# A change to a kernel

A Trainium2 kernel in raw Bass. Each change is traced through the code before it is run; then its result is given, and at the end why.

## The inputs

From the reference program:

~~~python
kernel_name = 'mk_prb_d1_jaxref_r4_a5697a'
_drawn_inputs = setup_inputs
def setup_inputs(seed: int=0):
    np.random.seed(seed)
    _w = jnp.asarray
    def _L0_attn_setup():
        import jax, jax.numpy as jnp
        import numpy as np
        DIM = 256
        B, N = (8, 1024)
        EPS = 1e-06
        key = jax.random.key(seed)
        k1, k2, k3, k4 = jax.random.split(key, 4)
        x = jax.random.normal(k1, (B, N, DIM), dtype=jnp.float32)
        s = 1.0 / np.sqrt(DIM)
        W_qkv = jax.random.uniform(k2, (3 * DIM, DIM), jnp.float32, -s, s)
        W_out = jax.random.uniform(k3, (DIM, DIM), jnp.float32, -s, s)
        b_out = jax.random.uniform(k4, (DIM,), jnp.float32, -s, s)
        return {'x': x, 'W_qkv': W_qkv, 'W_out': W_out, 'b_out': b_out}
    _L0_attn_in = _L0_attn_setup()
    def _L0_ffn_setup():
        import jax, jax.numpy as jnp
        import numpy as np
        B, T, C = (2, 128, 256)
        I = 1024
        E = 8
        K = 2
        key = jax.random.key(seed)
        ks = jax.random.split(key, 8)
        s = 0.02
        return {'x': jax.random.normal(ks[0], (B, T, C), jnp.float32), 'Wr1': jax.random.normal(ks[1], (C, C // 4), jnp.float32) * s, 'br1': jnp.zeros((C // 4,), jnp.float32), 'Wr2': jax.random.normal(ks[2], (C // 4, E), jnp.float32) * s, 'br2': jnp.zeros((E,), jnp.float32), 'Ws1': jax.random.normal(ks[3], (C, I), jnp.float32) * s, 'bs1': jnp.zeros((I,), jnp.float32), 'Ws2': jax.random.normal(ks[4], (I, C), jnp.float32) * s, 'bs2': jnp.zeros((C,), jnp.float32), 'We1': jax.random.normal(ks[5], (E, C, I), jnp.float32) * s, 'be1': jnp.zeros((E, I), jnp.float32), 'We2': jax.random.normal(ks[6], (E, I, C), jnp.float32) * s, 'be2': jnp.zeros((E, C), jnp.float32)}
    _L0_ffn_in = _L0_ffn_setup()
    _d = {'L0_attn_x': _L0_attn_in['x'], 'L0_attn_W_qkv': _L0_attn_in['W_qkv'], 'L0_attn_W_out': _L0_attn_in['W_out'], 'L0_attn_b_out': _L0_attn_in['b_out'], 'L0_ffn_Wr1': _L0_ffn_in['Wr1'], 'L0_ffn_br1': _L0_ffn_in['br1'], 'L0_ffn_Wr2': _L0_ffn_in['Wr2'], 'L0_ffn_br2': _L0_ffn_in['br2'], 'L0_ffn_Ws1': _L0_ffn_in['Ws1'], 'L0_ffn_bs1': _L0_ffn_in['bs1'], 'L0_ffn_Ws2': _L0_ffn_in['Ws2'], 'L0_ffn_bs2': _L0_ffn_in['bs2'], 'L0_ffn_We1': _L0_ffn_in['We1'], 'L0_ffn_be1': _L0_ffn_in['be1'], 'L0_ffn_We2': _L0_ffn_in['We2'], 'L0_ffn_be2': _L0_ffn_in['be2']}
    _x0 = _d['L0_attn_x']
    _d['L0_attn_x'] = jax.random.normal(jax.random.fold_in(jax.random.key(seed), 1), (8, 512, 256), dtype=_x0.dtype)
    del _x0
    return _d
def setup_inputs(seed=0):
    import zlib
    import numpy as np
    out = dict(_drawn_inputs(seed))
    spreads = {'L0_ffn_br1': (0.0, 0.1),
     'L0_ffn_br2': (0.0, 0.1),
     'L0_ffn_bs1': (0.0, 0.1),
     'L0_ffn_bs2': (0.0, 0.1),
     'L0_ffn_be1': (0.0, 0.35),
     'L0_ffn_be2': (0.0, 0.1)}
    factors = {'L0_attn_W_qkv': 3.697, 'L0_attn_W_out': 3.624}
    for name, (base, spread) in spreads.items():
        noise = np.random.default_rng([zlib.crc32(name.encode()), seed]).standard_normal(out[name].shape)
        drawn = base * np.exp(spread * noise) if base else spread * noise
        out[name] = jnp.asarray(drawn.astype(out[name].dtype))
    for name, factor in factors.items():
        out[name] = (out[name] * factor).astype(out[name].dtype)
    return out
~~~

## The kernel

This version passes the check below. Parts that the changes do not touch are left out, as marked.

~~~python
import concourse.bass as bass
from concourse import mybir
from contextlib import ExitStack
P = 128
ROWS, C, I, E = 4096, 256, 1024, 8
NB, SEQ = 8, 512
TB = SEQ // P
NG = ROWS // P
HID = C // 4
TILE = 256
NT = (2 * ROWS + E * (TILE - 1)) // TILE
NS = ROWS // TILE
N1 = NS // 2
N2 = N1 + NT
NALL = NT + NS
COLS = NT * 2
CHUNK = 1024
CE = 4
NCH = (E + 1) * CE
CH_OPEN = NCH - 2 * N1
SCR = 24
S_X, S_W, S_Q, S_KV, S_H = 256.0, 256.0, 64.0, 0.125, 64.0
LN_EPS, EPS = 1e-5, 1e-6
THREE = ((0, 0), (0, 1), (1, 0))
def build_program(nc, x, wts, wa, wr, br1, wr2, br2, b1, b2, bo, out):
    f32, f16, i32 = mybir.dt.float32, mybir.dt.float16, mybir.dt.int32
    ALU, ACT, AX = mybir.AluOpType, mybir.ActivationFunctionType, mybir.AxisListType
    ds = bass.ds
    SC = S_Q / (S_X * S_W)
    rows_d = nc.dram_tensor("rows_scratch", (ROWS, 2 * C), f16).ap()
    base_d = nc.dram_tensor("base_scratch", (ROWS, C), f32).ap()
# ... lines 32 to 36 left out
    base_s = base_d.rearrange("(b p u h) c -> u b p (h c)", b=NB, u=2, h=2)
    out_s = out.rearrange("(b p u h) c -> u b p (h c)", b=NB, u=2, h=2)
    ys_v = ys_d.rearrange("(j p h) c -> j p (h c)", p=P, h=2)
    ctx = ExitStack()
    with ctx:
        def sem(name):
            return ctx.enter_context(nc.semaphore(name))
        def sem2(name):
            return [sem(name + "_even"), sem(name + "_odd")]
        def sb(stack, name, shape, dt):
            return stack.enter_context(nc.sbuf_tensor(name, shape, dt))
        Wt = sb(ctx, "expert_weights", [P, NCH, 2, CHUNK], f16)
        stage = sb(ctx, "weight_stage", [P, 2, CHUNK], f32)
        xg = sb(ctx, "tile_rows", [P, 2, 2, 2 * C], f16)
        xt = sb(ctx, "tile_rows_T", [P, 2, 4, TILE], f16)
        list_i = sb(ctx, "list_rows", [P, COLS], i32)
        pos_i = sb(ctx, "places", [P, NG * 2], i32)
        wc = sb(ctx, "gate_weights", [P, NG, 2], f32)
        et = sb(ctx, "tile_experts", [1, 3, NT + 1], i32)
        b1s = sb(ctx, "b1_columns", [P, (E + 1) * 8], f32)
# ... lines 57 to 60 left out
        xT = sb(pa, "normed_T", [P, 2, 2, 2, SEQ], f16)
# ... lines 62 to 80 left out
        sd = sb(pa, "std", [P, 2, TB], f32)
        nw = sb(pa, "newton", [P, 4, TB], f32)
# ... lines 83 to 94 stand in the diff
        def carve(shape, dt, parts=P):
            n = 1
# ... lines 97 to 111 left out
        L = carve([NG, E], f32)
        tm = carve([NT * E], f32)
        tb = carve([NG, E], f32)
        M1, M2 = carve([NG, E], f32), carve([NG, E], f32)
        cx = carve([NG + 1, E], f16)
# ... lines 117 to 120 left out
        oh = carve([4 * TB, P + COLS], f16)
        prow, pcol = carve([NG * 2], f32), carve([NG * 2], f32)
        iota_p, iota_c = carve([P], f16), carve([COLS], f16)
        tok = carve([NG], f32)
        list_f = carve([COLS], f32)
        sm = carve([12, NG], f32)
        cum = carve([4, 2 * E], f32)
# ... lines 128 to 133 stand in the diff
        cmp_j = tm[0:1, 0:NT * E].rearrange("p (j e) -> p j e", e=E)
        bank = [ctx.enter_context(nc.psum_tensor(f"bank{i}", [P, 512], f32)) for i in range(8)]
        Q_B = (0, 1)
        KV_B = (2, 3)
# ... lines 138 to 140 left out
        UP_B = (2, 3, 5, 6)
        Y_B = (4, 7)
        def bank16(i):
            return bank[i][:, :].bitcast(f16)
        consts_up, small_in, b2_in, bsum_done = sem("consts_up"), sem("small_in"), sem("b2_in"), sem("bsum_done")
        w_in, wo_in, w_hi, w_lo = sem2("weight_loaded"), sem2("opening_weight_loaded"), sem("weight_hi_done"), sem("weight_lo_done")
        wr_hi, wr_lo = sem("router_weight_hi"), sem("router_weight_lo")
        x_in, xo_in, rows_st, base_st = sem2("x_loaded"), sem2("x_again_loaded"), sem2("rows_stored"), sem2("base_stored")
        stats_d, aggr_d, var_d, sd_d = sem("bn_stats_done"), sem("mean_var_step"), sem("var_done"), sem("std_done")
        nw_d, xn_d, xhi_d, xlo_d = sem("newton_step"), sem("normed_done"), sem("normed_hi_done"), sem("normed_lo_done")
        tr_d, xth_d, xtl_d = sem("transposed"), sem("xT_hi_done"), sem("xT_lo_done")
        hid_d, r_d, lg_ps, lg_d = sem("router_hidden_done"), sem("router_relu_done"), sem("logits_product"), sem("logits_done")
        q_ps, qr_d, q_hi, q_lo = sem("q_product"), sem("q_relu_done"), sem("q_hi_done"), sem("q_lo_done")
        kv_ps, kr_d, kv_hi, kv_lo = sem("kv_product"), sem("k_relu_done"), sem("kv_hi_done"), sem("kv_lo_done")
        kt_ps, kt_hi, kt_lo = sem("kvT_product"), sem("kvT_hi_done"), sem("kvT_lo_done")
# ... lines 156 to 162 stand in the diff
        up_ps, h_d, h_hi, h_lo = sem("up_product"), sem("silu_done"), sem("hidden_hi_done"), sem("hidden_lo_done")
        y_ps, y_ev, y_st = sem("down_product"), sem("down_evacuated"), sem2("y_stored")
        bs_in, bs_d = sem2("base_rows_in"), sem("base_added")
        idy_d, yg_in, cb, cb_d = sem2("gather_places_done"), sem2("expert_rows_in"), sem("combine_step"), sem("combined")
        lt_in, lt, lt_d, lt_st = sem2("late_base_in"), sem("late_step"), sem("late_combined"), sem2("late_stored")
        block = ctx.enter_context(nc.Block())
        def chunk_of(c, part):
            return Wt[:, ds(c, 1), part, :].rearrange("p a n -> p (a n)")
        @block.sync
        def _(sp):
            def batch(v, b):
                return v[ds(b, 1)].rearrange("a p n -> (a p) n")
            def shared(v, g, u):
                return v[u, ds(g, 1)].rearrange("a p n -> (a p) n")
# ... lines 177 to 218 left out
            def chunks(J):
                for i in range(2):
                    sp.wait_ge(w_lo, J * 2 + (CH_OPEN + 1 + i))
                    sp.dma_start(stage[:, i, :], wts[ds(J * 2 + (CH_OPEN + i), 1)].rearrange("a p n -> (a p) n")).then_inc(wo_in[i], 16)
            def opening(g, q, ahead, chunks_ahead=True):
                J = g * 2 + q
# ... lines 225 to 231 stand in the diff
                if chunks_ahead:
                    chunks(J + 1)
                sp.wait_ge(bs_d, J + 3)
# ... lines 235 to 241 left out
            def y_out(g, q):
                j = g * 2 + q
                sp.wait_ge(y_ev, j + (N1 + 3))
                sp.dma_start(ys_v[ds(j, 1)].rearrange("a p n -> (a p) n"), ysb[:, q, :]).then_inc(y_st[q], 16)
            with sp.Fori(0, NT // 2) as g:
                for q in range(2):
# ... lines 248 to 254 stand in the diff
            for u in range(2):
                sp.wait_ge(y_st[u], (N1 // 2 + 1) * 16)
# ... lines 257 to 259 left out
            def closing(g, u, ahead):
                i = g * 2 + u
                sp.wait_ge(cb_d, i + 3)
                sp.dma_start(shared(out_s, g + N1 // 2, u), ysb[:, 1 - u, :]).then_inc(y_st[1 - u], 16)
                if ahead:
                    base_load(g + 1, u)
                sp.wait_ge(lt_d, i + 3)
                sp.dma_start(shared(out_s, g, u), stage[:, u, 0:2 * C]).then_inc(lt_st[u], 16)
                if ahead:
                    sp.wait_ge(lt_st[u], g * 16 + 16)
                    late_load(g + 1, u)
# ... lines 271 to 280 left out
        def _(pool):
            for q in range(2):
                pool.dma_start(stage[:, q, :], wa[q]).then_inc(w_in[q], 16)
            for q in range(2):
                pool.sem_inc(rows_st[q], 16)
                pool.sem_inc(y_st[q], 16)
# ... lines 287 to 294 stand in the diff
            pool.memset(cx[:, NG, :], 0.0)
# ... lines 296 to 351 left out
            def closing(g, u, ahead):
                expert_rows(g, u, 0)
                expert_rows(g, u, 1)
                if ahead:
                    shared_rows(g + 1 + u, 1 - u)
# ... lines 357 to 364 left out
        def _(act):
            A = nc.scalar.activation
            def split_hi(q, turn, dst, loaded=w_in):
                act.wait_ge(loaded[q], turn * 16 + 16)
                A(dst, stage[:, q, :], ACT.Copy, scale=S_W).then_inc(w_hi, 1)
# ... lines 370 to 376 left out
            def xT_hi(b, q):
                act.wait_ge(tr_d, b * 2 + 1)
                A(xT[:, q, 0, :, :].rearrange("p c n -> p (c n)"), bank16(KV_B[0]), ACT.Copy).then_inc(xth_d, 1)
# ... lines 380 to 385 stand in the diff
                act.wait_ge(qr_d, b * 2 + h + 1)
                A(qs[:, 0, h, :], qr[:, h, :], ACT.Copy, bias=EPS * S_Q).then_inc(q_hi, 1)
            def kv_part(b, t):
                act.wait_ge(kv_ps, b * 4 + t + 1)
                A(kr[:, t % 2, :], bank[KV_B[t % 2]][:, 0:C], ACT.Relu, scale=SC).then_inc(kr_d, 1)
                A(vs[:, 0, t, :], bank[KV_B[t % 2]][:, C:2 * C], ACT.Copy, scale=SC)
                act.wait_ge(kr_d, b * 4 + t + 1)
                A(ks[:, 0, t, :], kr[:, t % 2, :], ACT.Copy, bias=EPS * S_Q).then_inc(kv_hi, 1)
            def kvT_hi(b):
                act.wait_ge(kt_ps, b + 1)
                A(kvT[:, 0, :, :], bank[KT_B][:, :].rearrange("p (h d) -> p h d", h=2), ACT.Copy,
                  scale=S_KV / (S_Q * S_Q)).then_inc(kt_hi, 1)
            def kvo_hi(b):
                act.wait_ge(ko_ps, b + 1)
# ... lines 400 to 422 stand in the diff
            A(Wr[:, 0, :, :], Wrf[:, :, :], ACT.Copy, scale=S_W).then_inc(wr_hi, 1)
            x_hi(0, 0, 0)
            std(1, 1)
# ... lines 426 to 456 stand in the diff
            act.wait_ge(dif_d, 2)
            A(sm[:, 5, :], sm[:, 4, :], ACT.Exp).then_inc(rexp, 1)
# ... lines 459 to 489 stand in the diff
            steps = [0]
            def link(ins):
                steps[0] += 1
                ins.then_inc(chain, 1)
                dve.wait_ge(chain, steps[0])
# ... lines 495 to 498 left out
            def chunk(b, i):
                c = b * 2 + i
                split_lo(c + 2, i % 2, chunk_of(c, 0), chunk_of(c, 1))
# ... lines 502 to 533 left out
                ins.then_inc(xn_d, 1)
# ... lines 535 to 543 stand in the diff
                                br2s.rearrange("p (a e) -> p a e", a=1).to_broadcast([P, TB, E]), ALU.add).then_inc(lg_d, 1)
            def q_part(b, h):
                dve.wait_ge(q_hi, b * 2 + h + 1)
                V.scalar_tensor_tensor(out=qs[:, 1, h, :], in0=qr[:, h, :], scalar=EPS * S_Q, in1=qs[:, 0, h, :],
                                       op0=ALU.add, op1=ALU.subtract).then_inc(q_lo, 1)
            def kv_part(b, t):
                dve.wait_ge(kv_hi, b * 4 + t + 1)
                V.scalar_tensor_tensor(out=vs[:, 1, t, :], in0=bank[KV_B[t % 2]][:, C:2 * C], scalar=SC, in1=vs[:, 0, t, :],
                                       op0=ALU.mult, op1=ALU.subtract)
                V.scalar_tensor_tensor(out=ks[:, 1, t, :], in0=kr[:, t % 2, :], scalar=EPS * S_Q, in1=ks[:, 0, t, :],
                                       op0=ALU.add, op1=ALU.subtract).then_inc(kv_lo, 1)
# ... lines 555 to 559 left out
            def kvo_lo(b):
                dve.wait_ge(ko_hi, b + 1)
                for h in range(2):
# ... lines 563 to 571 stand in the diff
                    dve.wait_ge(den_d, b * 4 + t + 1)
                    V.reciprocal(zz[:, 1, t:t + 1], zz[:, 0, t:t + 1]).then_inc(z_d, 1)
                    dve.wait_ge(z_d, b * 4 + t + 1)
                    V.scalar_tensor_tensor(out=xo[:, q, t * C:(t + 1) * C], in0=num[:, 0:C], scalar=zz[:, 1, t:t + 1],
                                           in1=xo[:, q, t * C:(t + 1) * C], op0=ALU.mult, op1=ALU.add).then_inc(n_d, 1)
            def batch(b, q, g):
# ... lines 578 to 596 stand in the diff
            V.scalar_tensor_tensor(out=Wr[:, 1, :, :], in0=Wrf[:, :, :], scalar=S_W, in1=Wr[:, 0, :, :],
                                   op0=ALU.mult, op1=ALU.subtract).then_inc(wr_lo, 1)
            x_lo(0, 0)
            stats(1, 1, 0)
# ... lines 601 to 613 stand in the diff
                for q in range(2):
# ... lines 615 to 668 stand in the diff
                    link(V.tensor_tensor(cum[:, d, E:2 * E], cum[:, s, E:2 * E], cum[:, s, E - k:2 * E - k], ALU.add))
                link(V.tensor_tensor(cmp_j, iota_j,
                                     cum[0:1, 0, E:2 * E].rearrange("p (a e) -> p a e", a=1).to_broadcast([1, NT, E]), ALU.is_ge))
                link(V.tensor_reduce(ej[:, 0, :], cmp_j, AX.X, ALU.add))
# ... lines 673 to 679 stand in the diff
                    link(V.tensor_tensor(ta, mask, tb, ALU.mult))
# ... lines 681 to 684 left out
                link(V.tensor_scalar(pint[:, 2, :], pos_i[:, :], 1, None, ALU.bitwise_and))
# ... lines 686 to 710 stand in the diff
                V.scalar_tensor_tensor(out=ysb[:, q, :].rearrange("p (h c) -> p h c", h=2),
# ... lines 712 to 752 stand in the diff
            opening(N1 // 2 - 1, 1, chunks_after=False)
# ... lines 754 to 760 stand in the diff
                for q in range(2):
# ... lines 762 to 767 left out
            def closing(g, u, ahead):
# ... lines 769 to 780 stand in the diff
                    ins = weigh(ysb[:, q, h * C:(h + 1) * C], 0, i * 4 + 4 * N1, 0, h)
# ... lines 782 to 792 left out
                for h in range(2):
                    ins = weigh(stage[:, u, h * C:(h + 1) * C], 1, i * 4, 1, h)
# ... lines 795 to 803 stand in the diff
            cam = [(c, a, m) for c in range(2) for a, m in THREE]
# ... lines 805 to 818 left out
            def router_logits(b):
                pe.wait_ge(r_d, b + 1)
# ... lines 821 to 834 stand in the diff
                        ins = mm(bank[KV_B[t % 2]][:, :], xT[:, q, a, c, t * P:(t + 1) * P], Wa[:, c, m, C:3 * C],
                                 start=(n == 0), stop=(n == 5))
                    ins.then_inc(kv_ps, 1)
# ... lines 838 to 849 left out
            def kvo_product(b):
                pe.wait_ge(kt_lo, b + 1)
                for h in range(2):
                    for n, (c, a, m) in enumerate(cam):
# ... lines 854 to 865 stand in the diff
                        ins = mm(bank[N_B if t % 2 == 0 else KT_B][:, 0:C + 1], qs[:, a, c, t * P:(t + 1) * P],
                                 kvo[:, m, c, 0:C + 1], start=(n == 0), stop=(n == 5))
                    ins.then_inc(n_ps, 1)
# ... lines 869 to 882 stand in the diff
            router_hidden(0, 0)
# ... lines 884 to 892 stand in the diff
            batch(NB - 2, 0, False)
            def rows_T(J, q, turn, opening=False):
                if opening:
                    pe.wait_ge(xo_rows[q], turn * 16 + 16)
                else:
                    pe.wait_ge(xg_in[q], turn * 32 + 32)
                for s in range(4):
                    for h in range(2):
# ... lines 901 to 909 stand in the diff
                        col = (2 * k + i) * P
                        for n, (c, a, m) in enumerate(cam):
                            ins = mm(bank[UP_B[k]][:, i * TILE:(i + 1) * TILE],
                                     Wt[:, ds(e4 + c, 1), a, col:col + P].rearrange("p a n -> p (a n)"),
                                     xt[:, q, 2 * m + c, :], start=(n == 0), stop=(n == 5))
                    ins.then_inc(up_ps, 1)
            def down(J, q, e4):
                pe.wait_ge(h_lo, J * 4 + 6)
                pe.wait_ge(y_ev, J + 1)
                for h in range(2):
                    for n, (i, a, m) in enumerate((i, a, m) for i in range(8) for a, m in THREE):
                        ins = mm(bank[Y_B[q]][:, h * C:(h + 1) * C], hs[:, q, a, i, h * P:(h + 1) * P],
                                 Wt[:, ds(e4 + (2 + i // 4), 1), m, i % 4 * C:(i % 4 + 1) * C].rearrange("p a n -> p (a n)"),
                                 start=(n == 0), stop=(n == 23))
                ins.then_inc(y_ps, 1)
# ... lines 925 to 928 left out
            pe.wait_ge(q_hi, b * 2 + 2)
# ... lines 930 to 951 stand in the diff
                n = NG - t
# ... lines 953 to 970 stand in the diff
            with pe.Fori(0, NT // 2) as g:
# ... lines 972 to 979 left out
            with pe.Fori(0, N1 // 2 - 1) as g:
                for u in range(2):
                    J = g * 2 + (N2 + u)
# ... lines 983 to 1018 left out
~~~

## The check

Each version is built for the chip and then run in the instruction-level simulator with its race detector on. The run must end, and the outputs must be finite and agree with the reference within bounds. A version can fail by a data race, a semaphore race, a deadlock, NaN or inf, wrong values, a read of memory that it has not written, or a refusal by the build. The simulator fills memory that was never written with NaN and refuses most reads of bytes that still belong to an earlier tile. The race detector takes semaphore waits and drains, with what follows from them, as order. Queue order serves between TensorE's matmuls and transposes, except in the row-tile case below; on another engine it does not order a compute instruction's write after an earlier compute instruction's read, whatever the distance. It also counts as data races, when nothing orders them, two engines on one PSUM bank and 32-partition quadrant, reads included; two matmuls from different row tiles of one tiling mode into one bank and quadrant; and two Pool instructions in which different Q7 cores both read or both write the same 16 partitions, the cores being counted from each operand's start partition. A wait on an engine's compute instruction covers its earlier compute instructions. Most reads of SBUF or PSUM bytes last written under another tensor's name are refused, padding included.

## Change 1, to the kernel above

~~~diff
--- before.py
+++ after.py
@@ -83,12 +83,13 @@
         rs = sb(pa, "scaled_rstd", [P, 2, TB], f32)
         zz = sb(pa, "attention_den", [P, 2, TB], f32)
         pa.close()
-        hb = sb(ctx, "hidden", [P, 2, 2 * TILE], f32)
+        hb = sb(ctx, "hidden", [P, 4, 2 * TILE], f32)
         hs = sb(ctx, "hidden_parts", [P, 2, 2, 8, TILE], f16)
         b2b = sb(ctx, "b2_rows", [P, E + 1, C], f32)
         yg = sb(ctx, "expert_rows", [P, 2, 4, C], f32)
         ysb = sb(ctx, "y_rows", [P, 2, 2 * C], f32)
-        bsb = sb(ctx, "base_rows", [P, 2, 2 * C], f32)
+        base_o = yg[:, 1, :, :].rearrange("p (q h) c -> p q (h c)", q=2)
+        base_c = stage[:, :, 2 * C:4 * C]
         bob = yg[:, 0, 0, :]
         scratch = Wt[:, SCR:NCH, :, :].rearrange("p a s n -> p (a s n)")
         at = [0]
@@ -128,6 +129,7 @@
         iota_j, ej = carve([NT, E], f32, 1), carve([2, NT], f32, 1)
         posf, pint = carve([NG, 2], f32), carve([3, NG * 2], i32)
         before, ones = carve([P], f16), carve([P], f16)
+        ranks = carve([NG + 1, E], f32)
         assert at[0] <= (NCH - SCR) * 2 * CHUNK
         ta = tm[:, 0:NG * E].rearrange("p (g e) -> p g e", e=E)
         cmp_m = tm[:, 0:E * 16].rearrange("p (e m) -> p e m", m=16)
@@ -156,7 +158,7 @@
         ko_ps, ko_hi, ko_lo = sem("kvo_product"), sem("kvo_hi_done"), sem("kvo_lo_done")
         n_ps, n_d, den_d, z_d = sem("num_product"), sem("attended"), sem("den_done"), sem("z_done")
         chain, rexp, dif_d, cx_d = sem("route_step"), sem("route_exp"), sem("route_dif"), sem("chosen_done")
-        rank_d, route_d = sem("rank_done"), sem("route_done")
+        rank_d, rank_read, route_d = sem("rank_done"), sem("rank_read"), sem("route_done")
         oh_d, tab_ps, tab_d, list_d = sem("one_hots_done"), sem("list_product"), sem("list_added"), sem("list_done")
         xo_rows, xg_in = sem2("opening_rows_in"), sem2("tile_rows_in")
         idx_d, tr3_d, xt_d = sem("gather_rows_done"), sem("tile_transposed"), sem("tile_T_done")
@@ -225,7 +227,7 @@
                 sp.wait_ge(bs_d, J + 1)
                 sp.wait_ge(base_st[0], NB // 2 * 16)
                 sp.wait_ge(base_st[1], NB // 2 * 16)
-                sp.dma_start(bsb[:, q, :], shared(base_s, g, q)).then_inc(bs_in[q], 16)
+                sp.dma_start(base_o[:, q, :], shared(base_s, g, q)).then_inc(bs_in[q], 16)
                 if ahead:
                     sp.wait_ge(tr3_d, J + 3)
                     sp.dma_start(xg[:, q, :, :].rearrange("p h n -> p (h n)"), shared(rows_s, g + 1, q)).then_inc(xo_rows[q], 16)
@@ -248,7 +250,7 @@
                     y_out(g, q)
             y_out(NT // 2, 0)
             def base_load(g, u):
-                sp.dma_start(bsb[:, 1 - u, :], shared(base_s, g + N1 // 2, u)).then_inc(bs_in[1 - u], 16)
+                sp.dma_start(base_c[:, 1 - u, :], shared(base_s, g + N1 // 2, u)).then_inc(bs_in[1 - u], 16)
             def late_load(g, u):
                 sp.dma_start(stage[:, u, 0:2 * C], shared(base_s, g, u)).then_inc(lt_in[u], 16)
             sp.wait_ge(w_lo, 2 + NCH)
@@ -287,8 +289,10 @@
                 pool.sem_inc(idy_d[q], 1)
             pool.sem_inc(n_d, 4)
             pool.sem_inc(idx_d, N1)
-            for s in (tr3_d, h_lo, y_ev, bs_d, cb_d, lt_d):
+            pool.sem_inc(tab_d, 1)
+            for s in (tr3_d, y_ev, bs_d, cb_d, lt_d):
                 pool.sem_inc(s, 2)
+            pool.sem_inc(h_lo, 4)
             pool.memset(ident[:, :], 0.0)
             pool.memset(before, 1.0)
             pool.memset(ones, 1.0)
@@ -380,6 +384,9 @@
             def router(b):
                 act.wait_ge(hid_d, b + 1)
                 A(rr[:, :], bank[N_B][0:HID, :], ACT.Relu, bias=br1s[:, 0:1], scale=1.0 / (S_X * S_W)).then_inc(r_d, 1)
+            def xT_lo(b, q):
+                act.wait_ge(tr_d, b * 2 + 2)
+                A(xT[:, q, 1, :, :].rearrange("p c n -> p (c n)"), bank16(KV_B[1]), ACT.Copy).then_inc(xtl_d, 1)
             def q_part(b, h):
                 act.wait_ge(q_ps, b * 2 + h + 1)
                 A(qr[:, h, :], bank[Q_B[h]][:, :], ACT.Relu, scale=SC).then_inc(qr_d, 1)
@@ -400,23 +407,27 @@
                 for h in range(2):
                     ins = A(kvo[:, 0, h, 0:C + 1], bank[KO_B[h]][:, 0:C + 1], ACT.Copy, scale=1.0 / S_W)
                 ins.then_inc(ko_hi, 1)
+            def rows_T(J, q):
+                act.wait_ge(tr3_d, J + 3)
+                A(xt[:, q, :, :].rearrange("p s n -> p (s n)"), bank16(Q_B[q]), ACT.Copy).then_inc(xt_d, 1)
             def chunk(b, i):
                 split_hi(i % 2, b + (1 + i // 2), chunk_of(b * 2 + i, 0))
             def batch(b, q, g):
                 std(b + 2, q)
                 kvT_hi(b)
                 router(b + 1)
+                kv_part(b + 1, 0)
                 kvo_hi(b)
-                kv_part(b + 1, 0)
+                kv_part(b + 1, 1)
                 x_hi(b + 2, q, g + 1)
-                kv_part(b + 1, 1)
+                kv_part(b + 1, 2)
                 chunk(b, 0)
-                kv_part(b + 1, 2)
                 kv_part(b + 1, 3)
                 chunk(b, 1)
+                q_part(b + 1, 0)
                 xT_hi(b + 2, q)
-                for h in range(2):
-                    q_part(b + 1, h)
+                xT_lo(b + 2, q)
+                q_part(b + 1, 1)
             act.preload_act_table(ACT.Sqrt)
             std(0, 0)
             act.wait_ge(small_in, 80)
@@ -426,31 +437,65 @@
             for q in range(2):
                 split_hi(q, 0, Wa[:, q, 0, :])
             xT_hi(0, 0)
+            xT_lo(0, 0)
             router(0)
             for t in range(TB):
                 kv_part(0, t)
                 if t == 1:
                     x_hi(1, 1, 0)
+            q_part(0, 0)
             xT_hi(1, 1)
-            for h in range(2):
-                q_part(0, h)
+            xT_lo(1, 1)
+            q_part(0, 1)
             with act.Fori(0, NB // 2 - 1) as g:
                 for q in range(2):
                     batch(g * 2 + q, q, g)
             b = NB - 2
             kvT_hi(b)
             router(b + 1)
+            kv_part(b + 1, 0)
             kvo_hi(b)
-            for t in range(TB):
-                kv_part(b + 1, t)
-                chunk(b, t)
+            kv_part(b + 1, 1)
+            chunk(b, 0)
+            kv_part(b + 1, 2)
+            chunk(b, 1)
+            kv_part(b + 1, 3)
+            chunk(b, 2)
             for h in range(2):
                 q_part(b + 1, h)
             b = NB - 1
+            chunk(b, 1)
             kvT_hi(b)
-            chunk(b + 1, 0)
+            rows_T(0, 0)
             kvo_hi(b)
-            chunk(b + 1, 1)
+            rows_T(1, 1)
+            act.preload_act_table(ACT.Silu)
+            chunk(b, 2)
+            chunk(b, 3)
+            def silus(J, q, eb):
+                for k in range(5):
+                    if k < 4:
+                        act.wait_ge(up_ps, J * 4 + k + 1)
+                        act.wait_ge(h_lo, J * 4 + k + 1)
+                        for i in range(2):
+                            ins = A(hb[:, k, i * TILE:(i + 1) * TILE], bank[UP_B[k]][:, i * TILE:(i + 1) * TILE], ACT.Silu,
+                                    bias=b1s[:, ds(eb + (2 * k + i), 1)], scale=1.0 / (S_X * S_W))
+                        ins.then_inc(h_d, 1)
+                    if k > 0:
+                        act.wait_ge(h_d, J * 4 + k)
+                        A(hs[:, q, 0, 2 * k - 2:2 * k, :].rearrange("p i n -> p (i n)"), hb[:, k - 1, :],
+                          ACT.Copy, scale=S_H).then_inc(h_hi, 1)
+            def opening(g, q, chunks=True):
+                J = g * 2 + q
+                silus(J + 1, 1 - q, 0)
+                if chunks:
+                    opening_chunks(J)
+                rows_T(J + 2, q)
+            def opening_chunks(J):
+                for i in range(2):
+                    split_hi(i, J, chunk_of(J * 2 + (CH_OPEN + i), 0), wo_in)
+            act.wait_ge(n_d, NB * 4 + 4)
+            silus(0, 0, 0)
             act.preload_act_table(ACT.Exp)
             act.wait_ge(dif_d, 1)
             A(tb, ta, ACT.Exp).then_inc(rexp, 1)
@@ -459,31 +504,28 @@
             act.wait_ge(dif_d, 3)
             A(sm[:, 9, :], sm[:, 8, :], ACT.Exp, scale=0.5).then_inc(rexp, 1)
             act.preload_act_table(ACT.Silu)
-            chunk(b + 1, 2)
-            chunk(b + 1, 3)
-            def silus(J, eb):
-                for k in range(4):
-                    act.wait_ge(up_ps, J * 4 + k + 1)
-                    act.wait_ge(h_lo, J * 4 + k + 1)
-                    for i in range(2):
-                        ins = A(hb[:, k % 2, i * TILE:(i + 1) * TILE], bank[UP_B[k]][:, i * TILE:(i + 1) * TILE], ACT.Silu,
-                                bias=b1s[:, ds(eb + (2 * k + i), 1)], scale=1.0 / (S_X * S_W))
-                    ins.then_inc(h_d, 1)
-            def opening(J):
-                silus(J + 1, 0)
-                for i in range(2):
-                    split_hi(i, J, chunk_of(J * 2 + (CH_OPEN + i), 0), wo_in)
-            silus(0, 0)
-            with act.Fori(0, N1 - 1) as J:
-                opening(J)
-            for i in range(2):
-                split_hi(i, N1 - 1, Wt[:, NCH - 2 + i, 0, :], wo_in)
+            for q in range(2):
+                opening(0, q)
+            with act.Fori(1, N1 // 2 - 1) as g:
+                for q in range(2):
+                    opening(g, q)
+            opening(N1 // 2 - 1, 0)
+            opening_chunks(N1 - 1)
             act.wait_ge(route_d, 1)
-            silus(N1, act.value_load(et[0:1, 2, 0:1], min_val=0, max_val=8 * E))
-            with act.Fori(1, NT) as j:
-                silus(j + N1, act.value_load(et[0:1, 2, ds(j, 1)], min_val=0, max_val=8 * E))
-            with act.Fori(N2, NALL) as J:
-                silus(J, 0)
+            silus(N1, 0, act.value_load(et[0:1, 2, 0:1], min_val=0, max_val=8 * E))
+            rows_T(N1 + 1, 1)
+            with act.Fori(0, NT // 2) as g:
+                for q in range(2):
+                    j = g * 2 + (1 + q)
+                    silus(j + N1, 1 - q, act.value_load(et[0:1, 2, ds(j, 1)], min_val=0, max_val=8 * E))
+                    rows_T(j + (N1 + 1), q)
+            with act.Fori(0, N1 // 2 - 1) as g:
+                for u in range(2):
+                    silus(g * 2 + (N2 + u), 1 - u, 0)
+                    rows_T(g * 2 + (N2 + 1 + u), u)
+            silus(NALL - 2, 1, 0)
+            rows_T(NALL - 1, 0)
+            silus(NALL - 1, 0, 0)
         @block.vector
         def _(dve):
             V = nc.vector
@@ -535,9 +577,6 @@
             def x_lo(b, q):
                 dve.wait_ge(xhi_d, b + 1)
                 V.tensor_tensor(xhl[:, q, :, 1, :], xn[:, :, :], xhl[:, q, :, 0, :], ALU.subtract).then_inc(xlo_d, 1)
-            def xT_lo(b, q):
-                dve.wait_ge(tr_d, b * 2 + 2)
-                V.tensor_copy(xT[:, q, 1, :, :].rearrange("p c n -> p (c n)"), bank16(KV_B[1])).then_inc(xtl_d, 1)
             def logits(b):
                 dve.wait_ge(lg_ps, b + 1)
                 V.tensor_tensor(L[:, ds(b * TB, TB), :], bank[N_B][:, 0:TB * E].rearrange("p (t e) -> p t e", e=E),
@@ -563,9 +602,10 @@
                     ins = V.scalar_tensor_tensor(out=kvo[:, 1, h, 0:C + 1], in0=bank[KO_B[h]][:, 0:C + 1], scalar=1.0 / S_W,
                                                  in1=kvo[:, 0, h, 0:C + 1], op0=ALU.mult, op1=ALU.subtract)
                 ins.then_inc(ko_lo, 1)
-            def attend(b, q, turn):
-                dve.wait_ge(xo_in[q], turn * 16 + 16)
-                for t in range(TB):
+            def attend(b, q, turn, tiles=range(TB)):
+                if tiles[0] == 0:
+                    dve.wait_ge(xo_in[q], turn * 16 + 16)
+                for t in tiles:
                     num = bank[N_B if t % 2 == 0 else KT_B]
                     dve.wait_ge(n_ps, b * 4 + t + 1)
                     V.tensor_scalar_add(zz[:, 0, t:t + 1], num[:, C:C + 1], EPS * S_Q * S_KV).then_inc(den_d, 1)
@@ -578,19 +618,19 @@
                 stats(b + 2, q, g + 1)
                 kvT_lo(b)
                 norm(b + 2, q)
+                kv_part(b + 1, 0)
                 kvo_lo(b)
+                kv_part(b + 1, 1)
                 logits(b + 1)
-                kv_part(b + 1, 0)
                 x_lo(b + 2, q)
-                kv_part(b + 1, 1)
+                kv_part(b + 1, 2)
+                attend(b, q, g, (0, 1))
+                kv_part(b + 1, 3)
+                attend(b, q, g, (2, 3))
                 chunk(b, 0)
-                kv_part(b + 1, 2)
-                kv_part(b + 1, 3)
-                attend(b, q, g)
+                q_part(b + 1, 0)
                 chunk(b, 1)
-                xT_lo(b + 2, q)
-                for h in range(2):
-                    q_part(b + 1, h)
+                q_part(b + 1, 1)
             stats(0, 0, 0)
             norm(0, 0, first=True)
             dve.wait_ge(wr_hi, 1)
@@ -601,13 +641,11 @@
             norm(1, 1)
             for q in range(2):
                 split_lo(q, q, Wa[:, q, 0, :], Wa[:, q, 1, :])
-            xT_lo(0, 0)
             logits(0)
             for t in range(TB):
                 kv_part(0, t)
                 if t == 1:
                     x_lo(1, 1)
-            xT_lo(1, 1)
             for h in range(2):
                 q_part(0, h)
             with dve.Fori(0, NB // 2 - 1) as g:
@@ -615,54 +653,55 @@
                     batch(g * 2 + q, q, g)
             b = NB - 2
             kvT_lo(b)
+            kv_part(b + 1, 0)
             kvo_lo(b)
+            kv_part(b + 1, 1)
             logits(b + 1)
-            for t in range(TB):
-                kv_part(b + 1, t)
-                chunk(b, t)
-            attend(b, 0, b // 2)
+            kv_part(b + 1, 2)
+            chunk(b, 0)
+            attend(b, 0, b // 2, (0, 1))
+            kv_part(b + 1, 3)
+            attend(b, 0, b // 2, (2, 3))
             for h in range(2):
+                chunk(b, 1 + h)
                 q_part(b + 1, h)
             b = NB - 1
+            chunk(b, 1)
             kvT_lo(b)
-            chunk(b + 1, 0)
             kvo_lo(b)
-            chunk(b + 1, 1)
             attend(b, 1, b // 2)
+            chunk(b, 2)
+            chunk(b, 3)
             def over_e(small):
                 return small.rearrange("p (g a) -> p g a", a=1).to_broadcast([P, NG, E])
             m1, a1, m2, a2, d2, x2, z, g2, dd, uu, den, tmp = (sm[:, k, :] for k in range(12))
-            dve.wait_ge(lg_d, NB)
-            dve.wait_ge(consts_up, 3)
             def choose(best, mask, first_at):
                 link(V.tensor_reduce(best, L, AX.X, ALU.max))
                 link(V.tensor_tensor(ta, L, over_e(best), ALU.is_equal))
                 link(V.scalar_tensor_tensor(out=ta, in0=ta, scalar=-float(E), in1=iota_e, op0=ALU.mult, op1=ALU.add))
                 link(V.tensor_reduce(first_at, ta, AX.X, ALU.min))
                 link(V.tensor_tensor(mask, ta, over_e(first_at), ALU.is_equal))
-            choose(m1, M1, a1)
-            V.tensor_tensor(ta, L, over_e(m1), ALU.subtract).then_inc(dif_d, 1)
-            dve.wait_ge(rexp, 1)
-            link(V.tensor_reduce(tmp, tb, AX.X, ALU.add))
-            link(V.reciprocal(z, tmp))
-            link(V.scalar_tensor_tensor(out=L, in0=M1, scalar=-1e30, in1=L, op0=ALU.mult, op1=ALU.add))
-            choose(m2, M2, a2)
-            V.tensor_tensor(d2, m2, m1, ALU.subtract).then_inc(dif_d, 1)
-            V.tensor_tensor(cx[:, 0:NG, :], M1, M2, ALU.add).then_inc(cx_d, 1)
-            dve.wait_ge(rexp, 2)
-            link(V.tensor_tensor(g2, x2, z, ALU.mult))
-            V.tensor_tensor(dd, g2, z, ALU.subtract).then_inc(dif_d, 1)
-            dve.wait_ge(rexp, 3)
-            link(V.tensor_scalar_add(den, uu, 1.0))
-            link(V.reciprocal(wc[:, :, 0], den))
-            link(V.tensor_tensor(wc[:, :, 1], uu, wc[:, :, 0], ALU.mult))
-            chunk(b + 1, 2)
-            chunk(b + 1, 3)
+            def choices():
+                dve.wait_ge(lg_d, NB)
+                dve.wait_ge(consts_up, 3)
+                choose(m1, M1, a1)
+                V.tensor_tensor(ta, L, over_e(m1), ALU.subtract).then_inc(dif_d, 1)
+                dve.wait_ge(rexp, 1)
+                link(V.tensor_reduce(tmp, tb, AX.X, ALU.add))
+                link(V.reciprocal(z, tmp))
+                link(V.scalar_tensor_tensor(out=L, in0=M1, scalar=-1e30, in1=L, op0=ALU.mult, op1=ALU.add))
+                choose(m2, M2, a2)
+                V.tensor_tensor(d2, m2, m1, ALU.subtract).then_inc(dif_d, 1)
+                V.tensor_tensor(cx[:, 0:NG, :], M1, M2, ALU.add).then_inc(cx_d, 1)
+                dve.wait_ge(rexp, 2)
+                link(V.tensor_tensor(g2, x2, z, ALU.mult))
+                V.tensor_tensor(dd, g2, z, ALU.subtract).then_inc(dif_d, 1)
+                dve.wait_ge(rexp, 3)
+                link(V.tensor_scalar_add(den, uu, 1.0))
+                link(V.reciprocal(wc[:, :, 0], den))
+                link(V.tensor_tensor(wc[:, :, 1], uu, wc[:, :, 0], ALU.mult))
             def places():
-                dve.wait_ge(rank_d, 1)
-                rank = bank[Q_B[1]][:, 0:(NG + 1) * E].rearrange("p (g e) -> p g e", e=E)
-                link(V.tensor_copy(cum[:, 3, 0:E], rank[:, NG, :]))
-                link(V.tensor_tensor(cmp_m, cum[:, 3, 0:E].rearrange("p (e a) -> p e a", a=1).to_broadcast([P, E, 16]),
+                link(V.tensor_tensor(cmp_m, ranks[:, NG, :].rearrange("p (e a) -> p e a", a=1).to_broadcast([P, E, 16]),
                                      iota_m, ALU.is_gt))
                 link(V.tensor_reduce(cum[:, 0, E:2 * E], cmp_m, AX.X, ALU.add))
                 for k, (s, d) in zip((1, 2, 4), ((0, 1), (1, 2), (2, 0))):
@@ -673,7 +712,7 @@
                 link(V.tensor_scalar_min(ej[:, 1, :], ej[:, 0, :], float(E - 1)))
                 for k, by in enumerate((1, CE, 8)):
                     link(V.tensor_scalar(et[:, k, 0:NT], ej[:, 1, :], float(by), float(by), ALU.mult, ALU.add))
-                link(V.scalar_tensor_tensor(out=tb, scalar=float(TILE), in1=rank[:, 0:NG, :],
+                link(V.scalar_tensor_tensor(out=tb, scalar=float(TILE), in1=ranks[:, 0:NG, :],
                                             in0=cum[:, 0, E - 1:2 * E - 1].rearrange("p (a e) -> p a e", a=1).to_broadcast([P, NG, E]),
                                             op0=ALU.mult, op1=ALU.add))
                 for s, mask in enumerate((M1, M2)):
@@ -686,25 +725,22 @@
                 link(V.tensor_copy(prow, pint[:, 0, :]))
                 V.tensor_tensor(pcol, pint[:, 1, :], pint[:, 2, :], ALU.add).then_inc(route_d, 1)
             def one_hots(m):
+                V.tensor_tensor(oh[:, :, 0:P], iota_p.rearrange("p (a n) -> p a n", a=1).to_broadcast([P, 4 * TB, P]),
+                                prow[:, ds(m * (4 * TB), 4 * TB)].rearrange("p (k a) -> p k a", a=1).to_broadcast([P, 4 * TB, P]),
+                                ALU.is_equal)
                 for k in range(4 * TB):
-                    V.tensor_scalar(oh[:, k, 0:P], iota_p, prow[:, ds(m * (4 * TB) + k, 1)], None, ALU.is_equal)
                     ins = V.tensor_scalar(oh[:, k, P:], iota_c, pcol[:, ds(m * (4 * TB) + k, 1)],
                                           tok[:, ds(m * (2 * TB) + k // 2, 1)], ALU.is_equal, ALU.mult)
                 ins.then_inc(oh_d, 1)
             def add_list(m, q):
                 dve.wait_ge(tab_ps, m + 1)
                 V.tensor_tensor(list_f, bank[Q_B[1 - q]][:, 0:COLS], list_f, ALU.add).then_inc(tab_d, 1)
-            def rows_T(J, q):
-                dve.wait_ge(tr3_d, J + 3)
-                V.tensor_copy(xt[:, q, :, :].rearrange("p s n -> p (s n)"), bank16(Q_B[q])).then_inc(xt_d, 1)
             def h_parts(J, q):
                 for k in range(4):
-                    dve.wait_ge(h_d, J * 4 + k + 1)
-                    hi = hs[:, q, 0, 2 * k:2 * k + 2, :].rearrange("p i n -> p (i n)")
-                    V.tensor_scalar(hi, hb[:, k % 2, :], S_H, None, ALU.mult).then_inc(h_hi, 1)
                     dve.wait_ge(h_hi, J * 4 + k + 1)
-                    V.scalar_tensor_tensor(out=hs[:, q, 1, 2 * k:2 * k + 2, :].rearrange("p i n -> p (i n)"), in0=hb[:, k % 2, :],
-                                           scalar=S_H, in1=hi, op0=ALU.mult, op1=ALU.subtract).then_inc(h_lo, 1)
+                    V.scalar_tensor_tensor(out=hs[:, q, 1, 2 * k:2 * k + 2, :].rearrange("p i n -> p (i n)"), in0=hb[:, k, :],
+                                           scalar=S_H, in1=hs[:, q, 0, 2 * k:2 * k + 2, :].rearrange("p i n -> p (i n)"),
+                                           op0=ALU.mult, op1=ALU.subtract).then_inc(h_lo, 1)
             def y_rows(J, q, turn, b2_row):
                 dve.wait_ge(y_ps, J + 1)
                 dve.wait_ge(y_st[q], turn * 16 + 16)
@@ -712,41 +748,41 @@
                                        in0=bank[Y_B[q]][:, :].rearrange("p (h c) -> p h c", h=2),
                                        scalar=1.0 / (S_H * S_W), in1=b2_row.to_broadcast([P, 2, C]),
                                        op0=ALU.mult, op1=ALU.add).then_inc(y_ev, 1)
-            def add_base(J, q, bs_turn, n):
+            def add_base(J, q, bs_turn, base):
                 dve.wait_ge(y_ev, J + 3)
                 dve.wait_ge(bs_in[q], bs_turn * 16 + 16)
-                V.tensor_tensor(ysb[:, q, :], ysb[:, q, :], bsb[:, q, :], ALU.add).then_inc(bs_d, 1)
+                V.tensor_tensor(ysb[:, q, :], ysb[:, q, :], base[:, q, :], ALU.add).then_inc(bs_d, 1)
             def chunks(J):
                 for i in range(2):
                     c = J * 2 + (CH_OPEN + i)
                     split_lo(c + 2, i, chunk_of(c, 0), chunk_of(c, 1))
-            def opening(g, q, route=False, listing=None, chunks_after=True):
+            def opening(g, q, listing=None, chunks_after=True):
                 J = g * 2 + q
                 h_parts(J + 1, 1 - q)
-                rows_T(J + 2, q)
-                if route:
-                    places()
                 if chunks_after:
                     chunks(J)
                 if listing is not None:
                     one_hots(listing)
                 y_rows(J, q, g, b2b[:, 0:1, :])
-                add_base(J, q, g, J)
+                add_base(J, q, g, base_o)
                 if listing is not None:
                     add_list(listing, q)
-            rows_T(0, 0)
-            rows_T(1, 1)
             h_parts(0, 0)
+            choices()
             dve.wait_ge(b2_in, 32)
             V.tensor_tensor(b2b[:, 0, :], b2b[:, 0, :], bob, ALU.add).then_inc(bsum_done, 1)
             dve.wait_ge(bsum_done, 1)
-            opening(0, 0, route=True)
+            opening(0, 0)
+            dve.wait_ge(rank_d, 1)
+            V.tensor_copy(ranks.rearrange("p g e -> p (g e)"), bank[Q_B[1]][:, 0:(NG + 1) * E]).then_inc(rank_read, 1)
+            dve.wait_ge(rank_read, 1)
+            opening(0, 1)
+            places()
             dve.wait_ge(route_d, 1)
-            opening(0, 1)
             with dve.Fori(1, N1 // 2 - 1) as g:
                 for q in range(2):
                     opening(g, q, listing=g * 2 + (q - 2))
-            dve.wait_ge(tab_d, 4)
+            dve.wait_ge(tab_d, 5)
             V.tensor_copy(list_i[:, :], list_f).then_inc(list_d, 1)
             opening(N1 // 2 - 1, 0)
             chunks(N1 - 1)
@@ -754,7 +790,6 @@
             def expert_tile(g, q):
                 j = g * 2 + q
                 h_parts(j + (N1 + 1), 1 - q)
-                rows_T(j + (N1 + 2), q)
                 ev = dve.value_load(et[0:1, 0, ds(j, 1)], min_val=0, max_val=E)
                 y_rows(j + N1, q, g + N1 // 2, b2b[:, ds(ev, 1), :])
             with dve.Fori(0, NT // 2) as g:
@@ -769,12 +804,10 @@
                 q = 1 - u
                 i = g * 2 + u
                 J = g * 2 + (N2 + u)
-                if ahead >= 1:
+                if ahead:
                     h_parts(J + 1, 1 - q)
-                if ahead >= 2:
-                    rows_T(J + 2, q)
                 y_rows(J, q, g + (N2 + u) // 2, b2b[:, 0:1, :])
-                add_base(J, q, g + N1 // 2, None)
+                add_base(J, q, g + N1 // 2, base_c)
                 dve.wait_ge(bs_d, i + (N1 + 3))
                 dve.wait_ge(yg_in[0], i * 64 + 64)
                 for h in range(2):
@@ -795,9 +828,9 @@
                 ins.then_inc(lt_d, 1)
             with dve.Fori(0, N1 // 2 - 1) as g:
                 for u in range(2):
-                    closing(g, u, 2)
-            closing(N1 // 2 - 1, 0, 1)
-            closing(N1 // 2 - 1, 1, 0)
+                    closing(g, u, True)
+            closing(N1 // 2 - 1, 0, True)
+            closing(N1 // 2 - 1, 1, False)
         @block.tensor
         def _(pe):
             mm = nc.tensor.matmul
@@ -821,14 +854,14 @@
                 for t in range(TB):
                     ins = mm(bank[N_B][:, t * E:(t + 1) * E], rr[:, t * P:(t + 1) * P], wr2s[:, :], start=True, stop=True)
                 ins.then_inc(lg_ps, 1)
-            def q_product(b, q):
-                for h in range(2):
+            def q_product(b, q, halves=(0, 1)):
+                for h in halves:
                     for n, (c, a, m) in enumerate(cam):
                         ins = mm(bank[Q_B[h]][:, :], Wa[:, c, a, h * P:(h + 1) * P], xT[:, q, m, c, :],
                                  start=(n == 0), stop=(n == 5))
                     ins.then_inc(q_ps, 1)
-            def kv_product(b, q):
-                for t in range(TB):
+            def kv_product(b, q, tiles=range(TB)):
+                for t in tiles:
                     if t >= 2:
                         pe.wait_ge(kv_lo, b * 4 + t - 1)
                     for n, (c, a, m) in enumerate(cam):
@@ -854,12 +887,13 @@
                         ins = mm(bank[KO_B[h]][:, 0:C], kvT[:, a, c, h * P:(h + 1) * P], Wa[:, c, m, 3 * C:4 * C],
                                  start=(n == 0), stop=(n == 5))
                 ins.then_inc(ko_ps, 1)
-            def num_product(b, logits_read):
-                pe.wait_ge(ko_lo, b + 1)
-                pe.wait_ge(q_lo, b * 2 + 2)
-                if logits_read:
-                    pe.wait_ge(lg_d, b + 2)
-                for t in range(TB):
+            def num_product(b, tiles, logits_read):
+                if tiles[0] == 0:
+                    pe.wait_ge(ko_lo, b + 1)
+                    pe.wait_ge(q_lo, b * 2 + 2)
+                    if logits_read:
+                        pe.wait_ge(lg_d, b + 2)
+                for t in tiles:
                     if t >= 2:
                         pe.wait_ge(n_d, b * 4 + t + 3)
                     for n, (c, a, m) in enumerate(cam):
@@ -869,14 +903,19 @@
             def batch(b, q, norm_ahead):
                 kvT_product(b)
                 router_hidden(b + 1, 1 - q)
+                kv_product(b + 1, 1 - q, (0,))
                 kvo_product(b)
+                kv_product(b + 1, 1 - q, (1,))
                 router_logits(b + 1)
-                kv_product(b + 1, 1 - q)
-                num_product(b, True)
+                kv_product(b + 1, 1 - q, (2,))
+                num_product(b, (0, 1), True)
+                kv_product(b + 1, 1 - q, (3,))
+                num_product(b, (2, 3), True)
+                q_product(b + 1, 1 - q, (0,))
                 if norm_ahead:
                     pe.wait_ge(kv_lo, b * 4 + 8)
                     transposes(b + 2, q)
-                q_product(b + 1, 1 - q)
+                q_product(b + 1, 1 - q, (1,))
             pe.wait_ge(consts_up, 2)
             transposes(0, 0)
             pe.wait_ge(wr_lo, 1)
@@ -884,9 +923,10 @@
             router_logits(0)
             pe.wait_ge(w_lo, 2)
             kv_product(0, 0)
+            q_product(0, 0, (0,))
             pe.wait_ge(kv_lo, TB)
             transposes(1, 1)
-            q_product(0, 0)
+            q_product(0, 0, (1,))
             with pe.Fori(0, NB // 2 - 1) as g:
                 for q in range(2):
                     batch(g * 2 + q, q, True)
@@ -901,9 +941,10 @@
                         ins = nc.tensor.transpose(bank16(Q_B[q])[:, s * TILE + h * P:s * TILE + (h + 1) * P],
                                                   xg[:, q, h, s * P:(s + 1) * P], ident[:, :])
                 ins.then_inc(tr3_d, 1)
-            def up(J, q, e4, first=False):
-                pe.wait_ge(xt_d, J + 1)
-                for k in range(4):
+            def up(J, q, e4, first=False, pairs=range(4)):
+                if pairs[0] == 0:
+                    pe.wait_ge(xt_d, J + 1)
+                for k in pairs:
                     if not first:
                         pe.wait_ge(h_d, J * 4 + (k - 3))
                     for i in range(2):
@@ -930,22 +971,23 @@
             rows_T(0, 0, 0, opening=True)
             rows_T(1, 1, 0, opening=True)
             kvo_product(b)
-            num_product(b, False)
-            pe.wait_ge(n_d, NB * 4 + 4)
             pe.wait_ge(w_lo, 2 + CE)
-            up(0, 0, 0, first=True)
+            up(0, 0, 0, first=True, pairs=(0, 1))
+            num_product(b, range(TB), False)
+            up(0, 0, 0, first=True, pairs=(2, 3))
             def opening(g, q, listing):
                 J = g * 2 + q
                 up(J + 1, 1 - q, 0)
+                pe.wait_ge(tab_d, g * 2 + (q - 1))
                 rows_T(J + 2, q, g + 1, opening=True)
                 down(J, q, 0)
                 pe.wait_ge(oh_d, listing + 1)
                 for k in range(4 * TB):
                     ins = mm(bank[Q_B[1 - q]][:, 0:COLS], oh[:, k, 0:P], oh[:, k, P:], start=(k == 0), stop=(k == 4 * TB - 1))
                 ins.then_inc(tab_ps, 1)
-                pe.wait_ge(tab_d, listing + 1)
             up(1, 1, 0)
             rows_T(2, 0, 1, opening=True)
+            down(0, 0, 0)
             pe.wait_ge(cx_d, 1)
             mm(bank[Q_B[1]][:, 0:(NG + 1) * E], before, cx.rearrange("p g e -> p (g e)"), start=True, stop=False)
             for t in range(NG):
@@ -953,18 +995,19 @@
                 ins = mm(bank[Q_B[1]][:, (t + 1) * E:(NG + 1) * E].rearrange("p (n e) -> p n e", e=E), ones,
                          cx[:, t:t + 1, :].to_broadcast([P, n, E]), start=False, stop=(t == NG - 1))
             ins.then_inc(rank_d, 1)
-            down(0, 0, 0)
             up(2, 0, 0)
-            pe.wait_ge(route_d, 1)
+            pe.wait_ge(rank_read, 1)
             rows_T(3, 1, 1, opening=True)
             down(1, 1, 0)
             with pe.Fori(1, N1 // 2 - 1) as g:
                 for q in range(2):
                     opening(g, q, g * 2 + (q - 2))
             up(N1 - 1, 1, 0)
+            pe.wait_ge(tab_d, 5)
             rows_T(N1, 0, 0)
             down(N1 - 2, 0, 0)
             pe.wait_ge(w_lo, 2 + NCH)
+            pe.wait_ge(route_d, 1)
             up(N1, 0, expert_of(0))
             rows_T(N1 + 1, 1, 0)
             down(N1 - 1, 1, 0)
~~~

### Trace

1. Diff, hunk by hunk.
- `hb` goes from 2 to 4 slots; `bsb` becomes `base_o` (in `yg[:, 1]`) and `base_c` (in `stage[:, :, 512:1024]`).
- `ranks` is carved in the scratch over `Wt` chunks 24..35; new semaphore `rank_read`.
- SP loads base rows into `base_o` and `base_c`.
- Pool gives `tab_d` 1 and `h_lo` 4 (formerly 2).
- ACT takes over `xT_lo`, `rows_T` and the hi parts of `hs`; attention is reordered; `silus(0, 0, 0)` follows a wait on `n_d`; the loops run by pairs.
- DVE splits `attend`, moves `choices()` after `h_parts(0, 0)`, copies `ranks`, moves `places()` after `opening(0, 1)`, rewrites `h_parts` and the one-hots.
- PE splits `q_product`, `kv_product`, `num_product` and `up`; the `route_d` wait moves later; the `tab_d` waits are shifted; the rank product follows `down(0, 0, 0)`.

2. `base_c`: `stage` is [P, 2, 1024] f32, so 2C:4C is 512:1024. `late_load` uses 0:512, which is disjoint. The closing loads stand behind `sp.wait_ge(w_lo, 2 + NCH)`, so every split has read `stage`. Closed.

3. `base_o` is `yg[:, 1]`, 4*C = 1024 elements, viewed as 2 x 512; `bob` is `yg[:, 0, 0]`, disjoint. Do phase-A tensors still live there? The load waits for `base_st[0]` and `base_st[1]` at NB // 2 * 16, which follow all the attended rows. Later expert gathers follow `y_st` waits, whose stores follow `y_ev` increments that DVE makes after the last opening `add_base`. Closed by those waits.

4. Attention banks. `up(0, ..., pairs=(0, 1))` writes banks 2 and 3. The last KV reads are on DVE before `chunk(b, 1)` with b = NB-1, and `w_lo` 2+CE is a small count. Do the kv reads of batch 7 precede it? `num_product` does not come first, but `kvo_product` of batch 7 needs `kt_lo`, which DVE gives after the last `kv_part`. Closed for those banks.
Pairs (2, 3) write banks 5 and 6 after `num_product`, whose last wait is `n_d` 28+3+3 = 34, which is 30 real tiles. Tiles 30 and 31 may be unread in `N_B` and `KT_B`. Whether those are banks 5 or 6 stands in lines 138 to 140, which are left out. If `KO_B` is (5, 6), `ko_lo` closes it. No finding is made.

5. Hidden-buffer counts on ACT. `h_lo` starts at 4. `silus` waits `h_lo` J*4+k+1, which is J*4+k-3 real increments. For J=1, k=0 that is 1 real: pair 0 of tile 0 has been read from slot 0. For k=3 it is 4 real. For J=0 the waits 1..4 are met by the preset. Four slots match four presets. Closed for `hb`.

6. The same semaphore on PE. `down` is printed in the kernel and no hunk touches it:
`pe.wait_ge(h_lo, J * 4 + 6)`.
With the old preset of 2, tile J complete gave 2 + 4(J+1) = J*4+6. With the new `pool.sem_inc(h_lo, 4)` tile J complete gives J*4+8. For J=0 the wait passes at 6, after two real increments (k=0, 1). `down` then reads `hs[:, q, a, i, ...]` for i 0..7, and i 4..7 are written by k=2 and k=3.

7. Does some other wait order those writes? Before `down(0, 0, 0)` PE runs `up(1, 1, 0)` and `rows_T(2, 0, 1, opening=True)`.
- `up(1)` waits `h_d` J*4+k-3, at k=3 that is 4. All four silus into `hb` are done. The ACT copy into `hs` for k=3 comes after the fourth silu, so `h_d` 4 does not cover it; `h_lo` of k=2 and 3 is on DVE and is not covered either.
- `xt_d` 2 comes from ACT `rows_T(1, 1)`, before `silus(0, 0, 0)`.
- `rows_T(2)` waits `xo_rows[0]` 32. SP issues that load after `bs_d`, `base_st` and `tr3_d` 3; none follows `h_lo`.
- `pe.wait_ge(y_ev, 1)` is met by the preset 2.
So DVE's `hs[:, 0, 1, 4:8]` writes (and ACT's hi write for k=3) are unordered with the matmul reads of `down(0)`. The Trainium skill's architecture page says the engines run in parallel and synchronise only through semaphores. This is a data race.

8. Middle trip, J=4: wait 22, complete is 24. `up(5)` waits `xt_d` 6, which ACT gives after `silus(4)`, so the hi parts are covered there. The last two lo parts are again uncovered. Last tile J=NALL-1: the wait also falls two short, with no later `up` at all. The shortfall holds throughout.

9. Would tile 0 read unwritten bytes first instead? After `h_d` 4 PE still runs the last pair of `up(1)`, 12 matmuls of 256 columns, then 8 transposes, then the i=0..3 matmuls of `down`. ACT needs two 512-column copies and DVE two 512-column operations in that time. In simulated time the data has likely landed, so missing order rather than missing bytes is the likely report.

10. `places()` and the scratch. It now runs after `opening(0, 1)`, so after `chunks(1)` (chunks 22, 23). ACT's `opening(1, 0)` splits chunk 2*2+20 = 24, the start of the scratch. The SP load for it waits `w_lo` 4+21 = 25, which chunk 22 meets before `places()`. `silus(3, ...)` waits `h_lo` 16, 12 real, from `h_parts(2)`, also before `places()`. PE's wait is now on `rank_read`, and its `route_d` wait stands after the openings. So nothing printed orders the ACT write of chunk 24 after `places()` works in the first carved buffers; `L` and `tm` look to be first, though the carve body is partly left out. A second probable data race, later than step 7.

11. `tab_d`: preset 1; in `opening(1, 1)` the wait is 2, so `add_list(0)` has read bank 1 before `rows_T` writes it. In `opening(1, 0)` the wait is 1 and bank 0 holds no list product. The end wait of 5 is 4 listings plus 1. Closed.

12. Rank product in bank 1: `up(1)` waited `xt_d` 2, so ACT had read bank 1; `rows_T(3)` waits `rank_read` 1, after the DVE copy. `ranks` is written by that copy before `places()` reads it. Closed.

13. Cycles: DVE runs `h_parts(0, 0)` before `choices()`, and ACT runs `silus(0, 0, 0)` before the Exp steps, in matching order. PE's `down(0)` precedes the `cx_d` wait, and DVE reaches `y_rows(0)` after `choices()`. No cycle appears.

14. Weighing: the preset of `h_lo` rose by 2 and PE's threshold in `down` did not, so every `down` lacks order against the last two lo writes, first at tile 0. That is independent of the schedule for a detector that works on order. The scratch overlap, if there is one, comes later and would also be a data race. A refused read of stale or unwritten `hs` bytes is possible only if timing is tighter than estimated. The forecast is a data race on `hs`.

Verdict before the run: it fails with a data race (chance of passing: 4 in 100).

### Result

The version deadlocked.

~~~text
DeadlockException: Deadlock detected!
simulate(): machine quiescent with 26 timeline(s) still parked — deadlock:
  core 0 I-1167: parked on SemWait { wait: SyncWait { sync_type: semaphore, id: 106, ant_name: Some("opening_weight_loaded_even"), wait_mode: sem_ge_imm, wait_value: Some(16), wait_reg: None }, receive_overhead_ns: 8 }
  core 0 I-171: parked on SemWait { wait: SyncWait { sync_type: semaphore, id: 109, ant_name: Some("weight_lo_done"), wait_mode: sem_ge_imm, wait_value: Some(21), wait_reg: None }, receive_overhead_ns: 0 }
  core 0 I-2398: parked on SemWait { wait: SyncWait { sync_type: semaphore, id: 108, ant_name: Some("weight_hi_done"), wait_mode: sem_ge_imm, wait_value: Some(23), wait_reg: None }, receive_overhead_ns: 7 }
  core 0 I-4200: parked on SemWait { wait: SyncWait { sync_type: semaphore, id: 164, ant_name: Some("opening_rows_in_even"), wait_mode: sem_ge_imm, wait_value: Some(32), wait_reg: None }, receive_overhead_ns: 29 }
[cut]
~~~

## Trying a fix

The printed part of the cut message shows `w_lo` short of 21, SP's first wait in `chunks(0)`. ACT awaits `wo_in[0]` 16, DVE `w_hi` 23, PE `xo_rows[0]` 32. The loop splits chunks 0..11; the rewritten tail splits 12, 13, 14, then 15, 16, 17. Deleting `chunk(b + 1, 2)` and `chunk(b + 1, 3)` lost 18 and 19, so both counts stop at 20. The repair must restore them on both engines; their old place after the gates adds no cycle. Two order slips also need mending, and a third is possible: `down` needs `J * 4 + 8` for the preset of 4; DVE's lost self-waits and ACT's looser `h_lo` wait leave `list_f`, likely under chunks 32 or 33, without `list_d` order; and ACT may need `route_d` before chunk 24.

~~~diff
--- before.py
+++ after.py
@@ -505,9 +505,13 @@
             A(sm[:, 9, :], sm[:, 8, :], ACT.Exp, scale=0.5).then_inc(rexp, 1)
             act.preload_act_table(ACT.Silu)
+            chunk(b + 1, 2)
+            chunk(b + 1, 3)
             for q in range(2):
                 opening(0, q)
+            act.wait_ge(route_d, 1)
             with act.Fori(1, N1 // 2 - 1) as g:
                 for q in range(2):
                     opening(g, q)
+            act.wait_ge(list_d, 1)
             opening(N1 // 2 - 1, 0)
             opening_chunks(N1 - 1)
@@ -770,4 +774,6 @@
             h_parts(0, 0)
             choices()
+            chunk(b + 1, 2)
+            chunk(b + 1, 3)
             dve.wait_ge(b2_in, 32)
             V.tensor_tensor(b2b[:, 0, :], b2b[:, 0, :], bob, ALU.add).then_inc(bsum_done, 1)
@@ -785,4 +791,5 @@
             dve.wait_ge(tab_d, 5)
             V.tensor_copy(list_i[:, :], list_f).then_inc(list_d, 1)
+            dve.wait_ge(list_d, 1)
             opening(N1 // 2 - 1, 0)
             chunks(N1 - 1)
@@ -956,5 +963,5 @@
                     ins.then_inc(up_ps, 1)
             def down(J, q, e4):
-                pe.wait_ge(h_lo, J * 4 + 6)
+                pe.wait_ge(h_lo, J * 4 + 8)
                 pe.wait_ge(y_ev, J + 1)
                 for h in range(2):
~~~

Two more splits bring `w_lo` and `w_hi` to 22, which releases SP, then ACT, DVE and PE. The `down` count now covers all four lo parts. ACT's `route_d` wait needs only tiles 0 to 2, already issued, and its `list_d` wait needs work up to tile 5, so no cycle appears. The left-out bank numbers, scratch layout and SP loads remain the risk: a race that the deadlock hid may still show. Chance of passing: 66 in 100.

The patched version passed the check.

The pass confirms that 18 and 19 were missing. The patch cures that, but no other hunk was tested alone, and the patched version was not run on a chip. The `route_d` and `list_d` waits rest on left-out `carve` lines and may over-order: with the first, ACT issues tile 3's SiLU only after `places()`. The pass does not show that either wait was needed. The forecast's "up to tile 5" is false: `h_parts(6)` also precedes `list_d`, though ACT has already issued `silus(6)`.

## Why change 1 failed

A count that a wait names must be reached by increments its waiter does not hold up. The code's arithmetic sets it: `CH_OPEN = NCH - 2 * N1` = 20 chunks before the openings. Before the change, 12 in the loop, four `chunk(b, t)` and four `chunk(b + 1, ...)` met it. A chip would hang too: the hang page of the Trainium skill names unsatisfiable semaphore waits as a cause.

The trace in hindsight. Step 13 went wrong: "No cycle appears." It compared engine order only and never counted increments of `w_lo`. Step 1 called the attention part "reordered", though four `chunk(b, t)` calls had become three. Listing `b * 2 + i` against `CH_OPEN` would have shown the gap. Step 10 assumed that chunk 22 would meet the wait of 25; with two splits missing, that value is never reached.

The threshold of `h_lo` is two short, as step 6 counts, and the patched version mends it with `J * 4 + 8`. But step 7 is wrong that nothing before the load for `rows_T(2)` follows `h_lo`. The message shows SP parked on `w_lo` 21 in `chunks(0)`, ahead of that load, and every DVE split that could bring the count to 21 comes after `h_parts(0, 0)`. Step 8 is wrong about J=4 in the same way: SP loads the rows of tile 6 after the `w_lo` waits of `chunks(4)`, which DVE meets in `chunks(3)`, after `h_parts(4, 0)`. So step 14's "every `down`" and "first at tile 0" are false too. In the openings other waits give the order; from the expert tiles on, no printed wait does, though the Pool's gather waits are left out. The failing run reached no `down` at all: PE is parked in `rows_T(2, 0, 1, opening=True)`, before `down(0, 0, 0)`.

Step 10's overlap at chunk 24 stays unproven: no printed line places `L` and `tm` there, and the patched version, which adds a `route_d` wait, cannot settle it. Step 11 counted `tab_d` but did not ask what orders later chunk writes after the read of `list_f`; whether the two share bytes rests on left-out lines, and the failing run stopped too early to show it.

To carry over. When a change redistributes calls that feed a counting semaphore, list every index before and after, and compare the total with the next wait's threshold, before looking for races.
